# Global attention followed by six windowed-attention and gated feed-forward layers

A Trainium2 kernel in raw Bass, and a series of changes to it. Each change is traced through the code, then its result is given.

The kernel first runs causal global attention over four sequences of 512 tokens, then six layers of windowed attention and a gated feed-forward block, with the running activations in `state`. The layer part is a software pipeline of 24 bodies, one per layer and sequence, each with four head groups; body `g` does the attention of `g` together with the feed-forward work of `f = g - 1`. SP loads weights, Pool splits operands into high and low parts and shifts tokens, PE multiplies into PSUM banks that the phases share, ACT does exponentials, logarithms and evacuations, and DVE does maxima, normalisation and residuals. Dependencies between engines are hand-written semaphores; in the layer part most counts grow by a fixed amount per group, per body or per layer, and the waits compute that count from `g`, `f`, `n` or `l`.

## The inputs

The reference program's inputs, by name, type and shape:

~~~text
L0_attn_x: float32 [4, 512, 128]
L0_attn_W_kqv: float32 [128, 384]
L0_attn_m: float32 [16, 1, 1]
L0_ffn_Wqkv: float32 [6, 128, 3072]
L0_ffn_q_scale: float32 [6, 64]
L0_ffn_k_scale: float32 [6, 64]
L0_ffn_Wo: float32 [6, 1024, 128]
L0_ffn_ln_g: float32 [6, 128]
L0_ffn_ln_b: float32 [6, 128]
L0_ffn_W1: float32 [6, 128, 682]
L0_ffn_b1: float32 [6, 682]
L0_ffn_W2: float32 [6, 341, 128]
L0_ffn_b2: float32 [6, 128]
~~~

## The kernel

This version passes the check below. Parts that the changes do not touch are left out, as marked.

~~~python
from contextlib import ExitStack
import numpy as np
import concourse.bass as bass
from concourse import mybir
F32 = mybir.dt.float32
F32R = mybir.dt.float32r
BF16 = mybir.dt.bfloat16
ALU = mybir.AluOpType
ACT = mybir.ActivationFunctionType
AX_X = mybir.AxisListType.X
P = 128
SEQS, TOK, D = 4, 512, 128
CHUNKS = TOK // P
HEADS = 16
GLOBAL_DIM = D // HEADS
GROUP = 4
SLOT = P // GROUP
MAX_ROW = 3 * GLOBAL_DIM + 4
GROUPS = SEQS * GROUP
STEPS = 2 * CHUNKS
DEPTH = 6
DIM_HEAD = 64
INNER = HEADS * DIM_HEAD
PAIRS = INNER // P
WINDOW = 32
QK_SCALE = 8.0
HALF_P = P // 2
REACH = HALF_P + WINDOW
NEAR = CHUNKS * REACH
TILES = 2 * CHUNKS
GPB = HEADS // GROUP
HALF_HEAD = DIM_HEAD // 2
FFN = int(D * 4 * 2 / 3)
FFN_TILES = [(j * P, min(P, FFN - j * P)) for j in range(-(-FFN // P))]
NF = len(FFN_TILES)
BODIES = DEPTH * SEQS
LN_EPS = 1e-5
MASKED = -1e30
NORM_SHIFT = 20
NORM_CAP = 1e12
LN_EXP = "natural_log_exp_and_others"
V_HALF = CHUNKS
V_W = 2
def rotary_constants():
# ... lines 45 to 56 left out
    return np.stack([np.tile(x[:, 0:HALF_HEAD].T, (GROUP, 1)) for x in tables], 1).astype(np.float32)
def shape_constants():
# ... lines 59 to 63 left out
    near = np.tile(np.where(seen, 0.0, MASKED), (1, CHUNKS))
    first = near.copy()
    first[:, 0:WINDOW] = MASKED
    def by_rows(a):
        return np.tile(a.reshape(2, WINDOW, -1).transpose(1, 0, 2).reshape(WINDOW, -1), (GROUP, 1))
    masks = np.concatenate([by_rows(np.eye(HALF_P)), by_rows(first), by_rows(near), np.eye(P)], 1).astype(np.float32)
    strips = [np.tile(a.reshape(GROUP, SLOT, P).transpose(1, 0, 2).reshape(SLOT, -1), (GROUP, 1))
# ... lines 71 to 93 left out
LOW_Q, LOW_K, SIGN_Q, SIGN_K, M_HI_Q, M_LO_Q, M_HI_K, M_LO_K, C_EPS, C_TINY, C_SHIFT, C_ZERO = range(12)
def build_program(nc, x, w_kqv, m, w_qkv, q_scale, k_scale, w_o, ln_g, ln_b, w_1, b_1, w_2, b_2,
                  rotary, masks, blocks, wide, out):
    with ExitStack() as ctx:
        def sb(name, shape, dt=F32):
            return ctx.enter_context(nc.sbuf_tensor(name, shape, dt))
        def sem(name):
            return ctx.enter_context(nc.semaphore(name))
        ring = [ctx.enter_context(nc.psum_tensor(f"ring{i}", [P, 2, 512], F32)) for i in range(4)]
# ... lines 103 to 116 left out
        def const(i, rows=P):
            return wide_sb[0:rows, 3 * P + 2 * TOK + i:3 * P + 2 * TOK + i + 1]
# ... lines 119 to 258 left out
        f_mean = sem("f_mean")
        f_cen = sem("f_cen")
        f_sq = sem("f_sq")
        f_var = sem("f_var")
# ... lines 263 to 270 left out
        f_w2 = sem("f_w2")
        f_x = sem("f_x")
        o_t = sem("o_t")
        o_e = sem("o_e")
        s_out = sem("out_stored")
        O_BANK, TURN_BANK = bank[6], bank[7]
# ... lines 277 to 284 left out
        RING = ring_order()
        PLACE = {step: at for at, step in enumerate(RING)}
# ... lines 287 to 298 left out
        TURNS = turn_order()
        NORMS = [x for x in TURNS if x[0] in "xy"]
        def ring_pair(phase, g, i):
            return ring[PLACE[phase, g, i] % 3]
        block = ctx.enter_context(nc.Block())
        @block.sync
        def _(sp):
            sp.dma_start(x_tok[:], x.rearrange("b (c p) d -> p (b c) d", p=P)).then_inc(s_x, 16)
            sp.dma_start(wide_sb[:], wide).then_inc(s_const, 16)
            sp.dma_start(mask_raw, masks).then_inc(s_const, 16)
            sp.dma_start(blocks_raw, blocks).then_inc(s_const, 16)
            sp.dma_start(wkqv_sb, w_kqv).then_inc(s_const, 16)
            sp.wait_ge(s_zero, 1)
            with nc.allow_non_contiguous_dma("sixteen numbers"):
                for r in range(3 * GLOBAL_DIM, 3 * GLOBAL_DIM + 4):
                    sp.dma_start(m_col[r:r + SLOT * (GROUP - 1) + 1:SLOT, :],
                                 m.rearrange("(g h) a b -> h (g a b)", g=GROUP)).then_inc(s_const, 16)
            sp.dma_start(rot_sb[:], rotary).then_inc(s_par, 16)
            def load_pair(l, pair):
                sp.dma_start(w_raw[:, pair % 2, :, :],
                             w_qkv[l, :, :].rearrange("d (t n) -> d t n", t=3)[:, :, pair * P:(pair + 1) * P]
                             ).then_inc(s_raw[pair % 2], 16)
            def load_wo(l):
                if not (isinstance(l, int) and l == 0):
                    sp.wait_ge(f_wo, SEQS * l)
                rows = w_o[l, :, :].rearrange("(g h x j) n -> h x j g n", g=GPB, h=GROUP, x=2)
                for h in range(GROUP):
                    for half in range(2):
                        sp.dma_start(wo_sb[h * SLOT:(h + 1) * SLOT, half::2, :], rows[h, half]).then_inc(s_wo, 16)
            def load_w1(l):
                if not (isinstance(l, int) and l == 0):
                    sp.wait_ge(s_w1s, l)
                sp.dma_start(w1_raw[:], w_1[l, :, :]).then_inc(s_w1, 16)
            def load_w2(l):
                if not (isinstance(l, int) and l == 0):
                    sp.wait_ge(f_w2, SEQS * l)
                sp.dma_start(w2_sb[:, 0:NF - 1, :], w_2[l, 0:(NF - 1) * P, :].rearrange("(a p) n -> p a n", p=P)
                             ).then_inc(s_w2, 16)
                sp.dma_start(w2_sb[0:FFN_TILES[-1][1], NF - 1, :], w_2[l, (NF - 1) * P:FFN, :]).then_inc(s_w2, 16)
            def body(g, l_rest=None, l_next=None):
                for p in range(PAIRS):
                    if l_next is not None:
                        if p == 0:
                            sp.wait_ge(s_w, PAIRS * l_next - 1)
                            load_pair(l_next, 0)
                        if p + 1 < PAIRS:
                            sp.wait_ge(s_w, PAIRS * l_next + p)
                            load_pair(l_next, p + 1)
                    if l_rest is not None:
                        if p == 0:
                            load_w1(l_rest)
                        if p == 2:
                            load_wo(l_rest)
                        if p == PAIRS - 1:
                            load_w2(l_rest)
# ... lines 354 to 372 left out
            load_w2(0)
            def layer(l, first=False, last=False):
                body(SEQS * l, l_rest=None if first else l)
                with sp.Fori(1, SEQS - 1) as s:
                    body(SEQS * l + s)
                body(SEQS * l + SEQS - 1, l_next=None if last else l + 1)
# ... lines 379 to 388 left out
        PARAM_LOADS = 1 + 4 * GROUP + 3 + 2 * NF
        CONST_LOADS = 4 + 4
        @block.gpsimd
        def _(pool):
            pool.memset(m_col[:], 0.0).then_inc(s_zero, 1)
            def split_pair(l, pair):
                loads = 16 * (PAIRS // 2 * l + pair // 2 + 1)
                split = PAIRS * l + pair + 1
                pool.wait_ge(s_raw[pair % 2], loads)
                grp, at = divmod(pair, 2)
                at = slice(DIM_HEAD * at, DIM_HEAD * (at + 1))
                own = slice(pair * P, (pair + 1) * P)
                raw = w_raw[:, pair % 2, :, :]
                raw_half = raw[:, 0:2, :].rearrange("p t (b x j) -> p t x b j", b=2, x=2)
                hi_half, lo_half = (w[:, :, grp, :, at].rearrange("p t x (b j) -> p t x b j", b=2) for w in (wqk_hi, wqk_lo))
                for half in range(2):
                    pool.tensor_tensor(hi_half[:, :, half, :, :], raw_half[:, :, half, :, :],
                                       zero.unsqueeze(2).unsqueeze(3).to_broadcast([P, 2, 2, HALF_HEAD]), ALU.add)
                pool.tensor_tensor(wv_hi[:, own], raw[:, V_W, :], zero.to_broadcast([P, P]), ALU.add).then_inc(p_hi, 1)
                pool.wait_ge(p_hi, split)
                for half in range(2):
                    pool.tensor_tensor(lo_half[:, :, half, :, :], raw_half[:, :, half, :, :],
                                       hi_half[:, :, half, :, :].bitcast(F32), ALU.subtract)
                pool.tensor_tensor(wv_lo[:, own], raw[:, V_W, :], wv_hi[:, own].bitcast(F32), ALU.subtract
                                   ).then_inc(s_w, 1)
            def sum_squares(n, i):
                pool.wait_ge(s_sq[i], n + 1)
                if not (isinstance(n, int) and n == 0):
                    pool.wait_ge(s_n2[i], n)
                pool.tensor_tensor(sq_sum[:, i, :], sq[:, i, 0, :], sq[:, i, 1, :], ALU.add).then_inc(s_ss[i], 1)
            def rotate(n, i):
                pool.wait_ge(s_tab[i], n + 1)
                pool.tensor_tensor(rotated[:, i, :, :], by_cos[:, i, :, :], by_sin[:, i, :, :], ALU.add
                                   ).then_inc(s_rot[i], 1)
            HALF = D // 2
            def shifted_input(g, ready):
                pool.wait_ge(f_x, ready)
                pool.tensor_tensor(scratch[0:HALF, 1:2], zero[0:HALF, :], zero[0:HALF, :], ALU.add)
                at = (g % SEQS) * TOK
                src = (state[0:HALF, bass.ds(at, TOK)], state[HALF:P, bass.ds(at, TOK - 1)])
                pool.tensor_copy(xs_hi[0:HALF, :], src[0])
                pool.tensor_copy(xs_hi[HALF:P, 1:TOK], src[1]).then_inc(s_xhi, 1)
                pool.wait_ge(s_xhi, g + 1)
                pool.tensor_tensor(scratch[0:HALF, 1:2], zero[0:HALF, :], zero[0:HALF, :], ALU.add)
                pool.tensor_tensor(xs_lo[0:HALF, :], src[0], xs_hi[0:HALF, :].bitcast(F32), ALU.subtract)
                pool.tensor_tensor(xs_lo[HALF:P, 1:TOK], src[1], xs_hi[HALF:P, 1:TOK].bitcast(F32), ALU.subtract
                                   ).then_inc(s_xs, 1)
                pool.wait_ge(s_xs, g + 1)
            def shift_tokens(f):
                pool.wait_ge(f_x, f + 1)
                pool.wait_ge(f_mid, f + 1)
                pool.tensor_tensor(scratch[0:HALF, 1:2], zero[0:HALF, :], zero[0:HALF, :], ALU.add)
                pool.tensor_copy(x_sh[0:HALF, :], x_mid[0:HALF, :])
                pool.tensor_copy(x_sh[HALF:P, 1:TOK], x_mid[HALF:P, 0:TOK - 1]).then_inc(f_sh, 1)
                pool.wait_ge(f_sh, f + 1)
            def split_w1(l):
                pool.wait_ge(s_w1, 16 * (l + 1))
                pool.wait_ge(f_x, SEQS * l + 1)
                pool.tensor_tensor(w1_hi[:], w1_raw[:], zero.to_broadcast([P, 2 * FFN]), ALU.add).then_inc(p_w1, 1)
                pool.wait_ge(p_w1, l + 1)
                pool.tensor_tensor(w1_lo[:], w1_raw[:], w1_hi[:].bitcast(F32), ALU.subtract).then_inc(s_w1s, 1)
            def body(g, first=False, l_next=None, last=False):
                for grp in range(GPB):
                    n = GPB * g + grp
                    if not (last and grp == GPB - 1):
                        for i in range(2):
                            sum_squares(n + 1, i)
                        for i in range(2):
                            rotate(n + 1, i)
                        if grp in (0, 2):
                            pool.wait_ge(s_rot[1], n + 2)
                    if grp == 0 and not first:
                        shift_tokens(g - 1)
                    if grp == 2 and not last:
                        pool.wait_ge(s_p[1], GPB * (g + 1))
                        pool.wait_ge(s_v, V_HALF * (2 * g + 2))
                        shifted_input(g + 1, 1 if first else g)
                    if l_next is not None:
                        pool.wait_ge(s_p[1], n + 1)
                        pool.wait_ge(s_v, V_HALF * (2 * g + (1 if grp < GPB // 2 else 2)))
                        for pair in (2 * grp, 2 * grp + 1):
                            split_pair(l_next, pair)
            pool.wait_ge(s_const, 16 * CONST_LOADS)
            def split_group(g, k):
                j = 2 * g + k
                pool.wait_ge(a_hi, j + 1)
                pool.tensor_tensor(part_hi[:], part_hi[:], (add_q, add_k)[k][:, g % GROUP, :], ALU.add).then_inc(a_mix, 1)
                pool.wait_ge(a_mix, j + 1)
                pool.tensor_tensor(qa[:, g % GROUP, :] if k == 0 else ka[g % GROUP], part_hi[:], scaled[:], ALU.add
                                   ).then_inc(a_qk, 1)
            for pair in range(PAIRS):
# ... lines 480 to 486 left out
            for i in range(2):
                rotate(0, i)
            def layer(l, first=False, last=False):
                body(SEQS * l, first=first)
                split_w1(l)
                with pool.Fori(1, SEQS - 1) as s:
                    body(SEQS * l + s)
                body(SEQS * l + SEQS - 1, l_next=None if last else l + 1, last=last)
# ... lines 495 to 500 left out
        def _(pe):
            def three(dst, lhs, rhs, stop=True):
                (lh, ll), (rh, rl) = lhs, rhs
                pe.matmul(dst, lh, rh, start=True, stop=False)
                pe.matmul(dst, lh, rl, start=False, stop=False)
                return pe.matmul(dst, ll, rh, start=False, stop=True)
            pe.wait_ge(s_const, 16 * CONST_LOADS)
            def ring_free(phase, g, i):
                at = PLACE[phase, g, i]
                if at >= 3:
                    old_phase, old_g, old_i = RING[at - 3]
                    pe.wait_ge(a_max if old_phase == 1 else a_exp, STEPS * old_g + old_i + 1)
            def turn_bank_free(what, i):
                at = TURNS.index((what, i))
                if at > 0:
                    old, n = TURNS[at - 1]
                    emptied = {"x": a_xte, "qk": a_hi, "v": a_ve, "max": a_qm, "out": a_oe, "y": a_state}[old]
                    pe.wait_ge(emptied, n + 1)
            def turn_x(what, s):
                turn_bank_free(what, s)
                pe.wait_ge(a_xn, NORMS.index((what, s)) + 1)
                for c in range(CHUNKS):
                    mm = pe.transpose(TURN_BANK[:, c * P:(c + 1) * P], x_nrm[:, c, :], eye)
                mm.then_inc(a_xt if what == "x" else a_yt, 1)
            def project_values(s):
                turn_bank_free("v", s)
                for c in range(CHUNKS):
                    mm = pe.matmul(TURN_BANK[:, c * P:(c + 1) * P], xn_t[s % 2][:, c * P:(c + 1) * P],
                                   wkqv_sb[:, 2 * P:3 * P], start=True, stop=True)
                mm.then_inc(a_v, 1)
# ... lines 531 to 539 left out
            def scores_by_query(g, i):
# ... lines 541 to 546 left out
                for j in range(2):
                    rows = slice(SLOT * (2 * pair + j), SLOT * (2 * pair + j + 1))
                    pe.matmul(dst[:, j, 0:n], qa[rows, g % GROUP, c * P:(c + 1) * P], ka[g % GROUP][rows, 0:n],
                              start=True, stop=False)
                for b in reversed(range(GROUP)):
                    for j in range(2):
                        rows = slice(SLOT * (2 * pair + j), SLOT * (2 * pair + j + 1))
                        mm = pe.matmul(dst[:, j, n - P + SLOT * b:n], eye_rows[rows, b, :], causal_rows[rows, b, SLOT * b:P],
                                       start=False, stop=(b == 0))
                mm.then_inc(a_s1, 1)
            def turn_max_rows(g):
                turn_bank_free("max", g)
                pe.wait_ge(a_max, STEPS * (g + 1))
                for c in range(CHUNKS):
                    mm = pe.transpose(TURN_BANK[:, c * P:(c + 1) * P], row_max[:, g % 2, c, :], eye)
                mm.then_inc(a_tn, 1)
            def scores_by_key(g, i):
# ... lines 564 to 569 left out
                for j in range(2):
                    rows = slice(SLOT * (2 * pair + j), SLOT * (2 * pair + j + 1))
                    pe.matmul(dst[:, j, 0:n], ka[g % GROUP][rows, c * P:(c + 1) * P], qa[rows, g % GROUP, c * P:TOK],
                              start=True, stop=False)
                for b in range(GROUP):
                    for j in range(2):
                        rows = slice(SLOT * (2 * pair + j), SLOT * (2 * pair + j + 1))
                        mm = pe.matmul(dst[:, j, 0:SLOT * (b + 1)], eye_rows[rows, b, :],
                                       causal_turned_rows[rows, b, 0:SLOT * (b + 1)],
                                       start=False, stop=(b == GROUP - 1))
                mm.then_inc(a_s2, 1)
            def attend_global(g, c):
# ... lines 582 to 594 left out
            def turn_group(g):
                turn_bank_free("out", g)
                pe.wait_ge(a_og, g + 1)
                for c in range(CHUNKS):
                    mm = pe.transpose(TURN_BANK[:, c * P:(c + 1) * P], o_group[:, c * P:(c + 1) * P], eye)
                mm.then_inc(a_ot, 1)
# ... lines 601 to 645 left out
            def head_rows(r):
                return slice(SLOT * r, SLOT * (r + 1))
            def half(e):
                return slice(HALF_P * e, HALF_P * (e + 1))
            def q_bank_free(n, g, grp, first):
                if not (isinstance(n, int) and n == 0):
                    pe.wait_ge(s_ln[0], n)
                if grp == 0:
                    pe.wait_ge(s_ve, V_HALF * (2 * g + 1))
                    if not (isinstance(g, int) and g == 0):
                        pe.wait_ge(f_x, g)
                if grp == 1 and not first:
                    pe.wait_ge(f_mid, g)
                if grp == 2:
                    pe.wait_ge(s_ve, V_HALF * (2 * g + 2))
                    if not first:
                        pe.wait_ge(f_ln, g)
                if grp == 3 and not first:
                    pe.wait_ge(f_gelu, NF * g - 1)
            def k_bank_free(n, g, grp, first):
                if not (isinstance(n, int) and n == 0):
                    pe.wait_ge(s_ln[1], n)
                if grp == 3 and not first:
                    pe.wait_ge(f_gelu, NF * g)
            def project(n, g, grp, i):
                if i == 0:
                    pe.wait_ge(s_w, PAIRS * (g // SEQS) + 2 * grp + 2)
                    if grp == 0:
                        pe.wait_ge(s_xs, g + 1)
                for x in range(2):
                    mm = three(ring[2 + i][:, x, :], (wqk_hi[:, i, grp, x, :], wqk_lo[:, i, grp, x, :]), (xs_hi, xs_lo))
                mm.then_inc(s_p[i], 1)
            def norm2(n, i):
                pe.wait_ge(s_tab[i], n + 1)
                pe.wait_ge(s_ss[i], n + 1)
                pe.matmul(bank[4 + 2 * i], head_ones, sq_sum[:, i, :], start=True, stop=True).then_inc(s_n2[i], 1)
# ... lines 682 to 695 left out
            def max_scores(n):
                pe.wait_ge(s_fin[0], n + 1)
                pe.wait_ge(s_fin[1], n + 1)
                if not (isinstance(n, int) and n == 0):
                    pe.wait_ge(s_nrm, n)
                for b in range(2):
                    for e in range(2):
                        for r in range(GROUP):
                            pe.matmul(bank[r][half(e), 0:NEAR], eye_half[head_rows(r), b, :],
                                      (near_first, near_mask)[e][head_rows(r), b, :], start=(b == 0), stop=False)
                for c in range(CHUNKS):
                    for x in range(2):
                        for e in range(2):
                            for r in range(GROUP):
                                at = HALF_P * (2 * c + e)
                                mm = pe.matmul(bank[r][half(e), c * REACH:(c + 1) * REACH],
                                               q_fin[head_rows(r), x, at:at + HALF_P],
                                               k_fin[head_rows(r), x, at:at + REACH], start=False,
                                               stop=(c == CHUNKS - 1 and x == 1))
                mm.then_inc(s_s, 1)
            def turn_max(n):
                pe.wait_ge(s_mx, 2 * n + 2)
                for c in range(CHUNKS):
                    mm = pe.matmul(bank[3][:, c * P:(c + 1) * P], neg_max[:, c, :], eye16, start=True, stop=True)
                mm.then_inc(s_tm, 1)
            def turned_scores(n):
                pe.wait_ge(s_nm, n + 1)
                for b in range(2):
                    for e in range(2):
                        for r in range(GROUP):
                            pe.matmul(bank[r][half(e), 0:NEAR], eye_half[head_rows(r), b, :],
                                      near_mask[head_rows(r), b, :], start=(b == 0), stop=False)
                for c in range(CHUNKS):
                    for x in range(2):
                        for e in range(2):
                            for r in range(GROUP):
                                at = HALF_P * (2 * c + e)
                                pe.matmul(bank[r][half(e), c * REACH:(c + 1) * REACH],
                                          k_fin[head_rows(r), x, WINDOW + at:WINDOW + at + HALF_P],
                                          q_fin[head_rows(r), x, at:at + REACH], start=False, stop=False)
                for e in range(2):
                    for r in range(GROUP):
                        row = slice(SLOT * r, SLOT * r + 1)
                        seen = neg_row[row, HALF_P * e:HALF_P * e + TOK].rearrange("p (c q) -> p c q", c=CHUNKS)
                        mm = pe.matmul(bank[r][half(e), 0:NEAR].rearrange("p (c q) -> p c q", c=CHUNKS),
                                       ones16[row, :], seen[:, :, 0:REACH], start=False, stop=True)
                mm.then_inc(s_st, 1)
            def attend_part(grp, x, e, dst, fresh):
                for i in range(CHUNKS):
                    tile = 2 * i + e
                    at = HALF_P * tile
                    q = min(REACH, TOK - at)
                    for r in range(GROUP):
                        head = GROUP * grp + r
                        first = head * DIM_HEAD + x * HALF_HEAD
                        w = ones32[half(e), :] if x == 2 else v_sb[half(e), i, first:first + HALF_HEAD]
                        yield (dst[head_rows(r), at:at + q], w, probs_t[half(e), r, i * REACH:i * REACH + q],
                               fresh and i == 0)
            def attend(n, g, grp, phase):
                if phase == 0:
                    pe.wait_ge(s_const, 16 * CONST_LOADS)
                    pe.wait_ge(s_e, 2 * n + 2)
                else:
                    pe.wait_ge(s_const, 16 * CONST_LOADS)
                    pe.wait_ge((s_half, s_sums)[phase - 1], n + 1)
                even, odd = ((2, 0), (1, 2), (0, 1))[phase]
                fresh = ((True, True), (True, False), (False, False))[phase]
                steps = list(zip(attend_part(grp, even, 0, bank[even], fresh[0]), attend_part(grp, odd, 1, bank[odd], fresh[1])))
                for at in range(0, len(steps), GROUP):
                    for side in range(2):
                        for step in steps[at:at + GROUP]:
                            dst, w, p, start = step[side]
                            mm = pe.matmul(dst, w, p, start=start, stop=True, skip_group_check=True)
                mm.then_inc((s_half, s_sums, s_o)[phase], 1)
            def out_proj(f, parts):
                l = f // SEQS
                if parts[0] == 0:
                    pe.wait_ge(s_nrm, GPB * (f + 1))
                    pe.wait_ge(s_wo, 16 * 2 * GROUP * (l + 1))
                for a in parts:
                    mm = pe.matmul(bank[5], wo_sb[:, a, :], o_feat[:, a, :], start=(a == 0), stop=(a == 2 * GPB - 1))
                if parts[-1] == 2 * GPB - 1:
                    mm.then_inc(f_wo, 1)
            def mean(f):
                pe.wait_ge(f_sh, f + 1)
                pe.matmul(bank[5], mean_w, x_sh[:], start=True, stop=True).then_inc(f_mean, 1)
            def var(f):
                pe.wait_ge(f_sq, f + 1)
                pe.matmul(bank[5], mean_w, sq_f[:], start=True, stop=True).then_inc(f_var, 1)
            def up(f, i):
                l = f // SEQS
                at, n = FFN_TILES[i % NF]
                off = at + (FFN if i < NF else 0)
                if i == 0:
                    pe.wait_ge(f_ylo, f + 1)
                    pe.wait_ge(s_w1s, l + 1)
                if i == NF:
                    pe.wait_ge(f_gelu, NF * (f + 1))
                three(bank[(5, 7, 4)[i % NF]][0:n, :], (w1_hi[:, off:off + n], w1_lo[:, off:off + n]), (y_hi, y_lo)
                      ).then_inc(f_h, 1)
            def down(f):
                l = f // SEQS
                pe.wait_ge(f_he, NF * (f + 1))
                pe.wait_ge(s_w2, 32 * (l + 1))
                for j, (_, n) in enumerate(FFN_TILES):
                    mm = pe.matmul(bank[5], w2_sb[0:n, j, :], gates[0:n, j, :], start=(j == 0), stop=(j == NF - 1))
                mm.then_inc(f_w2, 1)
            def body(g, first=False, last=False):
                f = g - 1
                for grp in range(GPB):
                    n = GPB * g + grp
                    nxt = not (last and grp == GPB - 1)
                    gn, grp_n = (g, grp + 1) if grp + 1 < GPB else (g + 1, 0)
                    ffn = not first
                    max_scores(n)
                    if nxt:
                        q_bank_free(n + 1, g, grp, first)
                        project(n + 1, gn, grp_n, 0)
                    turn_max(n)
                    if nxt:
                        k_bank_free(n + 1, g, grp, first)
                        project(n + 1, gn, grp_n, 1)
                    turned_scores(n)
                    if nxt:
                        norm2(n + 1, 0)
                    if ffn and grp == 0:
                        out_proj(f, range(0, 4))
                    if ffn and grp == 1:
                        mean(f)
                    if ffn and grp == 2:
                        up(f, 0)
                    if ffn and grp == 3:
                        up(f, 3)
                    attend(n, g, grp, 0)
                    if nxt:
                        norm2(n + 1, 1)
                    attend(n, g, grp, 1)
                    if ffn and grp == 0:
                        out_proj(f, range(4, 8))
                    if ffn and grp == 1:
                        var(f)
                    if ffn and grp == 2:
                        up(f, 1)
                    if ffn and grp == 3:
                        up(f, 4)
                    attend(n, g, grp, 2)
                    if ffn and grp in (2, 3):
                        if nxt:
                            pe.wait_ge(s_ln[0], n + 2)
                        up(f, (2, 5)[grp - 2])
                    if grp == 1:
                        value_tiles(g, 1, n + 1)
                    if grp == 3 and nxt:
                        value_tiles(g + 1, 0, n + 1, None if first else NF * (f + 1))
                    if ffn and grp == 3:
                        down(f)
            for i in range(2):
                project(0, 0, 0, i)
            for i in range(2):
                norm2(0, i)
            value_tiles(0, 0, 0)
            body(0, first=True)
            with pe.Fori(1, BODIES - 1) as g:
                body(g)
            body(BODIES - 1, last=True)
            f = BODIES - 1
            pe.wait_ge(f_x, f + 1)
            out_proj(f, range(0, 8))
            mean(f)
            var(f)
            pe.wait_ge(f_ln, f + 1)
            for i in range(2 * NF):
                up(f, i)
            down(f)
            pe.wait_ge(f_x, BODIES + 1)
            for i in range(SEQS * CHUNKS // 4):
                if i >= 2:
                    pe.wait_ge(o_e, 4 * (i - 1))
                for c in range(4):
# ... lines 875 to 878 left out
        def _(act):
            def rstd_of(what, s):
                n = NORMS.index((what, s))
                act.wait_ge(a_mv, n + 1)
                act.activation(rstd, mean_var[:, :, 1], ACT.Ln, bias=const(C_EPS)).then_inc(a_ln, 1)
                act.wait_ge(a_ln, n + 1)
                act.activation(rstd, rstd, ACT.Exp, scale=-0.5).then_inc(a_rstd, 1)
            def turned_x_out(s):
                act.wait_ge(a_xt, s + 1)
                act.activation(xn_t[s % 2][:], TURN_BANK[:], ACT.Copy).then_inc(a_xte, 1)
            def state_out(s):
                act.wait_ge(a_yt, s + 1)
                act.activation(state[:, s * TOK:(s + 1) * TOK], TURN_BANK[:], ACT.Copy).then_inc(a_state, 1)
# ... lines 892 to 914 left out
            def group_out(g):
                act.wait_ge(a_o, CHUNKS * (g + 1))
                if g > 0:
                    act.wait_ge(a_ot, g)
                act.activation(o_group[:], O_BANK[:], ACT.Copy).then_inc(a_og, 1)
            act.preload_act_table_set(LN_EXP)
            act.wait_ge(s_const, 16 * CONST_LOADS)
            rstd_of("x", 0)
            turned_x_out(0)
# ... lines 924 to 954 left out
            def square(n, i):
                act.wait_ge(s_p[i], n + 1)
                if not (isinstance(n, int) and n == 0):
                    act.wait_ge(s_ss[i], n)
                act.activation(sq[:, i, :, :], ring[2 + i][:], ACT.Square).then_inc(s_sq[i], 1)
            def rnorm(n, i):
                act.wait_ge(s_n2[i], n + 1)
                if not (isinstance(n, int) and n == 0):
                    act.wait_ge(s_fin[i], n)
                act.activation(r_norm[:, i, :], bank[4 + 2 * i], ACT.Ln, bias=const(C_TINY),
# ... lines 965 to 968 left out
            def values_local(g, half_):
                if half_ == 1 and not (isinstance(g, int) and g == 0):
                    act.wait_ge(s_o, GPB * g)
                if half_ == 0 and not (isinstance(g, int) and g == 0):
                    act.wait_ge(s_o, GPB * g - GPB // 2)
                for c, b in enumerate((6, 4, 7, 6)):
# ... lines 975 to 977 left out
            def max_row(n):
                act.wait_ge(s_tm, n + 1)
                if not (isinstance(n, int) and n == 0):
                    act.wait_ge(s_st, n)
                act.activation(neg_row[:, 0:TOK], bank[3], ACT.Copy).then_inc(s_nm, 1)
            def exps(n):
                act.wait_ge(s_st, n + 1)
                if not (isinstance(n, int) and n == 0):
                    act.wait_ge(s_o, n)
                for pair in range(2):
                    act.activation(probs_t[:, 2 * pair:2 * pair + 2, :], ring[pair][:, :, 0:NEAR], ACT.Exp
                                   ).then_inc(s_e, 1)
            def invert_sums(n):
                act.wait_ge(s_sums, n + 1)
                if not (isinstance(n, int) and n == 0):
                    act.wait_ge(s_nrm, n)
                act.activation(inv_sums[:], bank[2], ACT.Ln).then_inc(s_lns, 1)
                act.wait_ge(s_lns, n + 1)
                act.activation(inv_sums[:], inv_sums[:], ACT.Exp, scale=-1.0).then_inc(s_sum, 1)
            def square_f(f):
                act.wait_ge(f_cen, f + 1)
                act.activation(sq_f[:], x_cen[:], ACT.Square).then_inc(f_sq, 1)
            def rstd_ffn(f):
                act.wait_ge(f_var, f + 1)
                act.activation(rstd_f, bank[5], ACT.Ln, bias=const(C_EPS)).then_inc(f_ln, 1)
                act.wait_ge(f_ln, f + 1)
                act.activation(rstd_f, rstd_f, ACT.Exp, scale=-0.5).then_inc(f_rstd, 1)
            def gelus(f):
# ... lines 1006 to 1012 left out
                act.preload_act_table_set(LN_EXP)
            def body(g, first=False, last=False):
                f = g - 1
                for grp in range(GPB):
                    n = GPB * g + grp
                    nxt = not (last and grp == GPB - 1)
                    ffn = not first
                    if nxt:
                        square(n + 1, 0)
                    max_row(n)
                    if nxt:
                        square(n + 1, 1)
                    exps(n)
                    if nxt:
                        rnorm(n + 1, 0)
                    if ffn and grp == 1:
                        square_f(f)
                    if nxt:
                        rnorm(n + 1, 1)
                    invert_sums(n)
                    if ffn and grp == 1:
                        rstd_ffn(f)
                    if grp == 1:
                        values_local(g, 1)
                    if ffn and grp == 2:
                        gelus(f)
                    if grp == 3 and nxt:
                        values_local(g + 1, 0)
# ... lines 1041 to 1053 left out
        def _(dve):
# ... lines 1055 to 1059 left out
            dve.memset(ones16[:], 1.0).then_inc(v0, 1)
            dve.wait_ge(s_const, 16 * CONST_LOADS)
            dve.wait_ge(v0, 4)
            dve.tensor_copy(blocks_sb[:].rearrange("p a b c -> p (a b c)"), blocks_raw)
# ... lines 1064 to 1080 left out
            for i, (hi_row, lo_row) in enumerate(((M_HI_Q, M_LO_Q), (M_HI_K, M_LO_K))):
# ... lines 1082 to 1084 left out
                dve.scalar_tensor_tensor(out=m_cols[:, 4 * i:4 * i + 4], in0=m_round[:].bitcast(F32),
                                         scalar=const(hi_row), in1=m_cols[:, 4 * i:4 * i + 4],
                                         op0=ALU.mult, op1=ALU.add).then_inc(v0, 1)
                k += 1
                dve.wait_ge(v0, k)
# ... lines 1090 to 1116 left out
            def query_max(g, i):
                c, pair = divmod(i, 2)
                dve.wait_ge(a_s1, STEPS * g + i + 1)
                at = 2 * pair * SLOT + MAX_ROW
                dve.tensor_reduce(row_max[:, g % 2, c, at:at + SLOT + 1:SLOT], ring_pair(1, g, i)[:, :, 0:(c + 1) * P],
                                  AX_X, ALU.max, negate=True).then_inc(a_max, 1)
            def max_into_rows(g):
                dve.wait_ge(a_tn, g + 1)
                dve.tensor_tensor(qa[:, g % GROUP, :], TURN_BANK[:], qa[:, g % GROUP, :].bitcast(F32), ALU.add
                                  ).then_inc(a_qm, 1)
# ... lines 1127 to 1137 left out
            def add_residual(s):
                dve.wait_ge(a_oe, GROUP * (s + 1))
                xs_ = x_tok[:, s * CHUNKS:(s + 1) * CHUNKS, :]
                dve.tensor_tensor(xs_, xs_, o_glob, ALU.add).then_inc(a_x1, 1)
            mean_var_of("x", 0)
            normalise("x", 0)
# ... lines 1144 to 1172 left out
            HALF = D // 2
            for part in (xs_hi, xs_lo):
                dve.memset(part[HALF:P, 0:1].bitcast(F32), 0.0).then_inc(v0, 1)
            dve.memset(x_sh[HALF:P, 0:1], 0.0).then_inc(v0, 1)
            dve.memset(q_fin[:, :, TOK:], 0.0).then_inc(v0, 1)
            dve.memset(k_fin[:, :, 0:WINDOW], 0.0).then_inc(v0, 1)
            dve.tensor_scalar(scales[:, :, 2, :], scales[:, :, 1, :], -1.0, None, ALU.mult).then_inc(v0, 1)
            dve.wait_ge(v0, 24)
            dve.memset(scratch[:, 0:1], 0.0).then_inc(f_x, 1)
            def times_tables(n, l, i):
                dve.wait_ge(s_sq[i], n + 1)
# ... lines 1184 to 1218 left out
            def mid(f):
                dve.wait_ge(f_wo, f + 1)
                dve.wait_ge(f_x, f + 1)
                at = (f % SEQS) * TOK
                dve.tensor_tensor(x_mid[:], bank[5], state[:, bass.ds(at, TOK)], ALU.add).then_inc(f_mid, 1)
            def centre(f):
                dve.wait_ge(f_mean, f + 1)
                dve.tensor_tensor(x_cen[:], x_sh[:], bank[5], ALU.subtract).then_inc(f_cen, 1)
            def norm_ffn(f):
                l = f // SEQS
# ... lines 1229 to 1232 left out
                dve.wait_ge(f_y, f + 1)
                dve.tensor_scalar(y_hi, y_f[:], shift, None, ALU.add).then_inc(f_yhi, 1)
                dve.wait_ge(f_yhi, f + 1)
                dve.scalar_tensor_tensor(out=y_lo, in0=y_f[:], scalar=shift, in1=y_hi.bitcast(F32),
                                         op0=ALU.add, op1=ALU.subtract).then_inc(f_ylo, 1)
            def value(f, j):
                l = f // SEQS
# ... lines 1240 to 1242 left out
                dve.scalar_tensor_tensor(out=gates[0:n, j, :], in0=bank[(5, 7, 4)[j]][0:n, :],
                                         scalar=b1_sb[0:n, NF + j, bass.ds(l, 1)], in1=gates[0:n, j, :],
                                         op0=ALU.add, op1=ALU.mult).then_inc(f_he, 1)
            def residual(f):
                l = f // SEQS
                at = (f % SEQS) * TOK
                dve.wait_ge(f_w2, f + 1)
                dve.scalar_tensor_tensor(out=state[:, bass.ds(at, TOK)], in0=bank[5],
                                         scalar=vecs[:, 2, bass.ds(l, 1)], in1=x_mid[:],
                                         op0=ALU.add, op1=ALU.add).then_inc(f_x, 1)
            def body(g, first=False, last=False):
                f = g - 1
                ffn = not first
                for grp in range(GPB):
                    n = GPB * g + grp
                    nxt = not (last and grp == GPB - 1)
                    l = (g if grp + 1 < GPB else g + 1) // SEQS
                    if ffn and grp == 2:
                        norm_ffn(f)
                    maxima(n)
                    if nxt:
                        times_tables(n + 1, l, 0)
                        times_tables(n + 1, l, 1)
                    if ffn and grp == 1:
                        centre(f)
                    if ffn and grp == 3:
                        value(f, 0)
                    if nxt:
                        final(n + 1, 0)
                    if ffn and grp == 3:
                        value(f, 1)
                    if nxt:
                        final(n + 1, 1)
                    normalise_out(n, None if first else g, grp)
                    if ffn and grp == 0:
                        mid(f)
                    if ffn and grp == 3:
                        value(f, 2)
                        residual(f)
# ... lines 1282 to 1296 left out
            for i in range(SEQS * CHUNKS):
                dve.wait_ge(o_t, i // 4 + 1)
                dve.tensor_tensor(x_tok[:, i, :], x_tok[:, i, :], bank[(i // 4) % 2][:, (i % 4) * P:(i % 4 + 1) * P],
                                  ALU.add).then_inc(o_e, 1)
_INS = ['L0_attn_x', 'L0_attn_W_kqv', 'L0_attn_m', 'L0_ffn_Wqkv', 'L0_ffn_q_scale', 'L0_ffn_k_scale', 'L0_ffn_Wo',
        'L0_ffn_ln_g', 'L0_ffn_ln_b', 'L0_ffn_W1', 'L0_ffn_b1', 'L0_ffn_W2', 'L0_ffn_b2']
def kernel(**inputs):
# ... lines 1304 to 1310 left out
    for name, a in host:
        arrays[f"in_{name}"] = a
        args.append(nc.dram_tensor(f"in_{name}", a.shape, mybir.dt.from_np(a.dtype), kind="ExternalInput").ap())
    out = nc.dram_tensor("out_0", (SEQS, TOK, D), F32, kind="ExternalOutput").ap()
# ... lines 1315 to 1318 left out
~~~

## The check

Each version is built for the chip and then run in the instruction-level simulator with its race detector on. The run must end, and the outputs must be finite and agree with the reference within bounds. A version can fail by a data race (a PSUM bank conflict among them), a semaphore race, a deadlock, NaN or inf, wrong values, a read of memory that it has not written, or a refusal by the build. The simulator fills memory that was never written with NaN and refuses most reads of bytes that still belong to an earlier tile.

## Change 1, to the kernel above

~~~diff
--- before.py
+++ after.py
@@ -435,7 +435,8 @@
                                    ).then_inc(s_xs, 1)
                 pool.wait_ge(s_xs, g + 1)
             def shift_tokens(f):
-                pool.wait_ge(f_x, f + 1)
+                if not (isinstance(f, int) and f == 0):
+                    pool.wait_ge(f_cen, f)
                 pool.wait_ge(f_mid, f + 1)
                 pool.tensor_tensor(scratch[0:HALF, 1:2], zero[0:HALF, :], zero[0:HALF, :], ALU.add)
                 pool.tensor_copy(x_sh[0:HALF, :], x_mid[0:HALF, :])
~~~

In `shift_tokens`, the Pool wait on `f_x` for `f + 1` is replaced by a wait on `f_cen` for `f`, left out when `f` is the integer 0. Two things are to be checked: whether every read of `x_sh` by `mean` and `centre` for `f - 1` is complete before the copies overwrite it, and whether `f_mid` alone orders the reads of `x_mid` behind `mid(f)`.

`mean(f)` reads `x_sh` after `pe.wait_ge(f_sh, f + 1)`, and its matmul increments `f_mean`. `centre(f)` waits for `f_mean` at `f + 1`, reads `x_sh` into `x_cen` and increments `f_cen` once. Calls 0 to f - 1 of `centre` leave `f_cen` at f; at f = 5 the wait asks for 5, and `centre(4)` supplies it on completion, after `mean(4)` has completed. Both reads for `f - 1` are therefore over before either copy overwrites `x_sh`. When f is 0 at run time the wait asks for 0, and there is no earlier read by `mean` or `centre`.

`mid(f)` writes `x_mid`, and that instruction carries `.then_inc(f_mid, 1)`. Calls 0 to f make f + 1, the exact count in `pool.wait_ge(f_mid, f + 1)`, so the copies read the finished `x_mid`. `mid(f)` also waits for `f_x` at `f + 1`, so what the dropped wait ordered still lies ahead of the copies. On DVE `centre(f - 1)` stands in group 1 of `body(f)` and `mid(f)` in group 0 of `body(f + 1)`, so the new count needs no later Pool work.

Verdict: it passes the check.

Result: the version passed the check.

## Change 2, to the kernel above

~~~diff
--- before.py
+++ after.py
@@ -422,8 +422,8 @@
                                    ).then_inc(s_rot[i], 1)
             HALF = D // 2
             def shifted_input(g, ready):
+                pool.wait_ge(s_const, 16 * CONST_LOADS)
                 pool.wait_ge(f_x, ready)
-                pool.tensor_tensor(scratch[0:HALF, 1:2], zero[0:HALF, :], zero[0:HALF, :], ALU.add)
                 at = (g % SEQS) * TOK
                 src = (state[0:HALF, bass.ds(at, TOK)], state[HALF:P, bass.ds(at, TOK - 1)])
                 pool.tensor_copy(xs_hi[0:HALF, :], src[0])
~~~

`shifted_input` gains a wait on `s_const` ahead of its `f_x` wait and loses the first `tensor_tensor` on `scratch`. Two things are to be checked: whether both `tensor_copy` reads of `state` are ordered behind the DVE writes that `f_x` counts with no instruction between wait and copy, and whether `s_const` has reached `16 * CONST_LOADS` without depending on Pool work after this call.

`residual(f)` writes `state` at `(f % SEQS) * TOK` and leaves `f_x` at f + 2. `shifted_input(g + 1, g)` reads slot (g + 1) % 4, which from g = 3 on was last written by `residual(g - 3)`, at count g - 1; the wait asks for g. Both copies stand behind `pool.wait_ge(f_x, ready)`, which needs no instruction after it to hold them. The dropped `tensor_tensor` read `zero` and wrote `scratch[0:HALF, 1:2]`, operands of neither copy.

The Trainium skill's page "GPSIMD Engine Reference" says a Q7 core may start the next Pool instruction while others still run the last one. In the bodies the instruction in front is now `rotate(n + 1, 1)`, and in group 2 `pool.wait_ge(s_rot[1], n + 2)` asks for exactly its increment, so it has completed on all cores.

`CONST_LOADS` is 8, so `s_const` must reach 128: eight SP loads of 16. Only the four into `m_col` wait, for `s_zero`, which Pool's first instruction raises. Pool passes `pool.wait_ge(s_const, 16 * CONST_LOADS)` before its layers, so the new wait finds its count already there.

Verdict: it passes the check.

Result: the version passed the check.

## Change 3, on top of change 1

~~~diff
--- before.py
+++ after.py
@@ -422,8 +422,8 @@
                                    ).then_inc(s_rot[i], 1)
             HALF = D // 2
             def shifted_input(g, ready):
+                pool.wait_ge(s_const, 16 * CONST_LOADS)
                 pool.wait_ge(f_x, ready)
-                pool.tensor_tensor(scratch[0:HALF, 1:2], zero[0:HALF, :], zero[0:HALF, :], ALU.add)
                 at = (g % SEQS) * TOK
                 src = (state[0:HALF, bass.ds(at, TOK)], state[HALF:P, bass.ds(at, TOK - 1)])
                 pool.tensor_copy(xs_hi[0:HALF, :], src[0])
~~~

`shifted_input` now waits on `s_const` before `f_x` and no longer issues its first `tensor_tensor` on `scratch`. Two things are to be checked: whether its `f_x` wait alone orders both copies out of `state` behind `residual`, given that `shift_tokens` waits on `f_cen` and `f_mid`, and whether the copies into `xs_hi` start only after `project` and `value_tiles` have finished with its previous contents.

`shift_tokens(g - 1)` in group 0 of Pool's body waits for `f_cen` and `f_mid`; `shifted_input(g + 1, g)` in group 2 carries its own `pool.wait_ge(f_x, ready)`. `residual(k)` writes slot k % 4 of `state` and brings `f_x` to k + 2. The slot read for g + 1 = 7 is 3, written by `residual(3)` at count 5, while `ready` is 6. Both copies issue after that wait, so neither depends on what `shift_tokens` waited for. The added `s_const` count of 128 was already passed by Pool ahead of its layers.

`three` reads `xs_hi` and `xs_lo` for every projection. The last one for g is `project(4g + 3, g, 3, 1)`, which brings `s_p[1]` to 4g + 4, and Pool waits for `GPB * (g + 1)`, the same number. Pool then waits for `s_v` at `V_HALF * (2 * g + 2)`, four for each of the two `value_tiles` halves for every index from 0 to g. Both waits stand before the call. The Pool instruction in front, `rotate(n + 1, 1)`, is finished too: `pool.wait_ge(s_rot[1], n + 2)` asks for its increment. The copies start with the old contents consumed and Pool idle.

Verdict: it passes the check.

Result: the version passed the check.
